# A change to a kernel

A Trainium2 kernel in Tile for eight cores. Each change is traced through the code before it is run; then its result is given, and at the end why.

## The inputs

From the reference program:

~~~python
kernel_name = 'mk_xattn_ffn_d2_seqx_r4_96589d'
~~~

The reference program's inputs, by name, type and shape, before any split over the cores:

~~~text
x: bfloat16 [4, 1024, 256]
ctx_1024: bfloat16 [4, 77, 256]
L0_xattn_Wq: bfloat16 [256, 256]
L0_xattn_bq: bfloat16 [256]
L0_xattn_Wk: bfloat16 [256, 256]
L0_xattn_bk: bfloat16 [256]
L0_xattn_Wv: bfloat16 [256, 256]
L0_xattn_bv: bfloat16 [256]
L0_xattn_Wo: bfloat16 [256, 256]
L0_xattn_bo: bfloat16 [256]
L0_ffn_gate: bfloat16 [256, 8]
L0_ffn_W1: bfloat16 [8, 256, 512]
L0_ffn_b1: bfloat16 [8, 512]
L0_ffn_W2: bfloat16 [8, 512, 256]
L0_ffn_b2: bfloat16 [8, 256]
L1_xattn_Wq: bfloat16 [256, 1024]
L1_xattn_Wk: bfloat16 [256, 1024]
L1_xattn_Wv: bfloat16 [256, 1024]
L1_xattn_Wo: bfloat16 [1024, 256]
L1_xattn_bo: bfloat16 [256]
L1_xattn_q_gamma: bfloat16 [64]
L1_xattn_q_beta: bfloat16 [64]
L1_xattn_k_gamma: bfloat16 [64]
L1_xattn_k_beta: bfloat16 [64]
L1_ffn_gate_w: bfloat16 [8, 256]
L1_ffn_w1: bfloat16 [8, 256, 1024]
L1_ffn_b1: bfloat16 [8, 1024]
L1_ffn_w2: bfloat16 [8, 1024, 256]
L1_ffn_b2: bfloat16 [8, 256]
~~~

## The kernel

This version passes the check below. Parts that the changes do not touch are left out, as marked.

~~~python
import concourse.bass as bass
import concourse.tile as tile
from concourse import mybir, replica_groups
from concourse.libnrt import PhysicalAddress
from contextlib import ExitStack
ACT = mybir.ActivationFunctionType
ALU = mybir.AluOpType
AX = mybir.AxisListType
F32 = mybir.dt.float32
BF = mybir.dt.bfloat16
GROUP = [list(range(8))]
def input_shard_spec():
    return {
        "x": (("core_a", "core_b"), "hbm", None),
        "ctx_1024": (("core_a", "core_b"), None, None),
    }
class Task:
    def __init__(self, gen, prio, after=(), lat=0.0):
        self.gen, self.prio, self.after, self.lat = gen, prio, list(after), lat
        self.ready, self.done = 0.0, None
def run_tasks(tasks):
    now = 0.0
    left = list(tasks)
    while left:
        best, soon = None, None
        for k in left:
            if any(a.done is None for a in k.after):
                continue
            r = max([k.ready] + [a.done + k.lat for a in k.after])
            if r <= now and (best is None or k.prio < best.prio):
                best = k
            if soon is None or r < soon:
                soon = r
        if best is None:
            now = soon
            continue
        try:
            pe, lat = next(best.gen)
            now += pe
            best.ready = now + lat
        except StopIteration:
            best.done = max(now, best.ready)
            left.remove(best)
def kernel(tc, ins, outs):
    nc = tc.nc
    out = outs[0]
    V, S, G, T = nc.vector, nc.scalar, nc.gpsimd, nc.tensor
    P = 128
    SC = 77
    with ExitStack() as es:
        cst = es.enter_context(tc.sbuf_pool(name="cst", bufs=1))
        wk = es.enter_context(tc.sbuf_pool(name="wk", bufs=2))
        xp = es.enter_context(tc.sbuf_pool(name="xp", bufs=4))
        hp = es.enter_context(tc.sbuf_pool(name="hp", bufs=3))
        p1 = es.enter_context(tc.psum_pool(name="p1", bufs=4))
        p2 = es.enter_context(tc.psum_pool(name="p2", bufs=2))
        pid = nc.partition_id()
        def loadw(name, src, shape, eng=nc.sync):
            t = cst.tile(shape, BF, name=name)
            eng.dma_start(out=t[:], in_=src)
            return t
        kd = "(k p) n -> p k n"
        ident = cst.tile([P, P], BF, name="ident")
        G.memset(ident[:], 0.0)
        G.affine_select(out=ident[:], in_=ident[:], compare_op=ALU.not_equal, fill=1.0, base=0,
                        pattern=[[-1, P]], channel_multiplier=1)
        xr = cst.tile([P, 4, 256], BF, name="xr", tag="xr")
        xv = ins["x"][0].rearrange("(h p t) d -> h p t d", h=2, t=2)
        nc.sync.dma_start(out=xr[:, 0:2], in_=xv[0])
        ctx = cst.tile([SC, 256], BF, name="ctx")
        nc.scalar.dma_start(out=ctx[:], in_=ins["ctx_1024"][0])
        nc.sync.dma_start(out=xr[:, 2:4], in_=xv[1])
        wk0 = loadw("wk0", ins["L0_xattn_Wk"].rearrange(kd, p=P), [P, 2, 256])
        wq0 = loadw("wq0", ins["L0_xattn_Wq"].rearrange(kd, p=P), [P, 2, 256])
        wv0 = loadw("wv0", ins["L0_xattn_Wv"].rearrange(kd, p=P), [P, 2, 256])
        rowa = cst.tile([4, P], BF, name="rowa")
        r2 = "(a b) -> a b"
        nc.sync.dma_start(out=rowa[0:2, :], in_=ins["L0_xattn_bq"].rearrange(r2, b=P))
        nc.sync.dma_start(out=rowa[2:4, :], in_=ins["L0_xattn_bk"].rearrange(r2, b=P))
        brow = cst.tile([P, 3, 256], BF, name="brow")
# ... lines 81 to 85 left out
        rows = cst.tile([104, P], BF, name="rows")
# ... lines 87 to 92 left out
        b2p = cst.tile([P, 2, 256], BF, name="b2p")
        V.memset(b2p[:], 0.0)
        g1r = cst.tile([P, 256], BF, name="g1r")
        V.memset(g1r[:], 0.0)
        nc.sync.dma_start(out=g1r[0:8, :], in_=ins["L1_ffn_gate_w"][:, :])
        wv1 = loadw("wv1", ins["L1_xattn_Wv"].rearrange(kd, p=P), [P, 2, 1024])
        wo0 = loadw("wo0", ins["L0_xattn_Wo"].rearrange(kd, p=P), [P, 2, 256])
        g0 = loadw("g0", ins["L0_ffn_gate"].rearrange(kd, p=P), [P, 2, 8])
        nc.sync.dma_start(out=b2p[0:8, 0, :], in_=ins["L0_ffn_b2"][:, :])
        nc.sync.dma_start(out=b2p[0:8, 1, :], in_=ins["L1_ffn_b2"][:, :])
        w10 = cst.tile([P, 8, 2, 512], BF, name="w10", tag="A")
        w20 = cst.tile([P, 8, 4, 256], BF, name="w20", tag="B")
        def load_ffn0(e):
            nc.sync.dma_start(out=w10[:, e:e + 2], in_=ins["L0_ffn_W1"][e:e + 2].rearrange("e (k p) n -> p e k n", p=P))
            nc.sync.dma_start(out=w20[:, e:e + 2], in_=ins["L0_ffn_W2"][e:e + 2].rearrange("e (k p) n -> p e k n", p=P))
        load_ffn0(0)
        w11 = cst.tile([P, 8, 2, 1024], BF, name="w11")
        w21 = cst.tile([P, 8, 8, 256], BF, name="w21")
        nhalf = cst.tile([P, 16], F32, name="nhalf")
        V.memset(nhalf[:], -0.5)
        ones = cst.tile([P, P], BF, name="ones")
        V.memset(ones[:], 1.0)
        mk8 = cst.tile([P, 8], BF, name="mk8")
        V.memset(mk8[:], 1.0)
        G.affine_select(out=mk8[:], in_=mk8[:], compare_op=ALU.is_ge, fill=0.0, base=0,
                        pattern=[[-16, 8]], channel_multiplier=1)
        G.affine_select(out=mk8[:], in_=mk8[:], compare_op=ALU.is_ge, fill=0.0, base=15,
                        pattern=[[16, 8]], channel_multiplier=-1)
        def rstd(var_ap, np_, n, scale=1.0, name="rs"):
            v = wk.tile([P, 16], F32, name=name + "v", tag="rsv", bufs=3)
            r = wk.tile([P, 16], F32, name=name, tag="rs", bufs=3)
            V.tensor_scalar(out=v[0:np_, 0:n], in0=var_ap, scalar1=scale, scalar2=1e-5, op0=ALU.mult, op1=ALU.add)
            G.tensor_tensor(out=r[0:np_, 0:n], in0=v[0:np_, 0:n], in1=nhalf[0:np_, 0:n], op=ALU.pow)
            return r
        def ln_half(xh, xT, name, xn=None):
            mv = wk.tile([P, 2, 2], F32, name="mv", tag="mv")
            for i in range(2):
                st = wk.tile([P, 6], F32, name="st", tag="st")
                V.bn_stats(out=st[:], in_=xh[:, i, :])
                V.bn_aggr(out=mv[:, i, :], in_=st[:])
            rs = rstd(mv[:, :, 1], P, 2)
            if xn is None:
                xn = wk.tile([P, 2, 256], BF, name="xn", tag="xn")
            for i in range(2):
                V.tensor_scalar(out=xn[:, i, :], in0=xh[:, i, :], scalar1=mv[:, i, 0:1],
                                scalar2=rs[:, i:i + 1], op0=ALU.subtract, op1=ALU.mult)
            yield 0.0, 3.0
            pt = p1.tile([P, 2, 256], BF, name="pt", tag="a")
            for k in range(2):
                for i in range(2):
                    T.transpose(pt[:, k, i * P:(i + 1) * P], xn[:, i, k * P:(k + 1) * P], ident[:])
            S.copy(out=xT[:], in_=pt[:])
            yield 0.25, 0.8
        def drain(g):
            for _ in g:
                pass
        blockA = ExitStack()
        stat = cst.tile([P, 2, 10], F32, name="stat")
        V.memset(stat[:], 1.0)
        peer = cst.tile([P, 2, 10], F32, name="peer")
        ccA = blockA.enter_context(tc.collective(replica_groups=GROUP, alternate_barrier_sems=True, shared_outs=[peer[:]], sems=1))
        xT0 = [wk.tile([P, 2, 256], BF, name=f"xT0{h}", tag="xT", bufs=4) for h in range(2)]
        lg = [ln_half(xr[:, 2 * h:2 * h + 2], xT0[h], "a0") for h in range(2)]
        next(lg[0])
        pc = p1.tile([P, 4], BF, name="pc", tag="a")
        T.transpose(pc[:], rowa[:], ident[0:4, 0:4])
        cols0 = cst.tile([P, 4], F32, name="cols0")
        pcx = p1.tile([P, 2, 80], BF, name="pcx", tag="a")
        for k in range(2):
            T.transpose(pcx[:, k, 0:SC], ctx[:, k * P:(k + 1) * P], ident[0:SC, 0:SC])
        cT = cst.tile([P, 2, SC], BF, name="cT")
        S.copy(out=cT[:], in_=pcx[:, :, 0:SC])
        S.copy(out=cols0[:], in_=pc[:])
        S.mul(out=cols0[:, 0:2], in_=cols0[:, 0:2], mul=0.25)
        next(lg[0])
        next(lg[1])
        cTr = cst.tile([P, 2, 17, SC], BF, name="cTr", tag="cTr")
        kbd = cst.tile([P, 2, 8, SC], BF, name="kbd", tag="kbd")
        for j in range(2):
            pk = p1.tile([P, SC], F32, name="pk", tag="a")
            for k in range(2):
                T.matmul(pk[:], lhsT=wk0[:, k, j * P:(j + 1) * P], rhs=cT[:, k, :], start=k == 0, stop=k == 1)
            kT = wk.tile([P, SC], BF, name="kT", tag="kT")
# ... lines 176 to 181 left out
        M = cst.tile([P, 10, 16], F32, name="M")
        G.memset(M[:], 1.0)
        G.affine_select(out=M[:], in_=M[:], compare_op=ALU.is_ge, fill=0.0, base=0,
                        pattern=[[128, 10], [-77, 16]], channel_multiplier=1)
        G.affine_select(out=M[:], in_=M[:], compare_op=ALU.is_ge, fill=0.0, base=76,
                        pattern=[[-128, 10], [77, 16]], channel_multiplier=-1)
        qT = wk.tile([P, 2, 512], BF, name="qT0", tag="tT", bufs=3)
        for j in range(2):
            pq = p1.tile([P, 512], F32, name="pq", tag="a")
# ... lines 191 to 195 left out
        NR = [128, 128, 128, 128, 104]
        E0a = cst.tile([P, 2, 5, 512], BF, name="E0", tag="Z")
        E0 = [E0a[:, j] for j in range(2)]
        for j in range(2):
            for t in range(5):
                n = NR[t]
                c = j * 5 + t
                ps = p1.tile([P, 512], F32, name="ps", tag="a")
# ... lines 204 to 212 left out
        for arm in tc.SwitchCoreId([mybir.EngineType.Pool], n=128):
# ... lines 214 to 218 left out
        with tc.manual_schedule(engines={mybir.EngineType.SP}):
            V.tensor_copy(out=w10[0:1, 2, 0, 0:1], in_=peer[0:1, 0, 0:1])
            load_ffn0(2)
            wq1 = loadw("wq1", ins["L1_xattn_Wq"].rearrange(kd, p=P), [P, 2, 1024])
            load_ffn0(4)
            load_ffn0(6)
            wo1 = loadw("wo1", ins["L1_xattn_Wo"].rearrange(kd, p=P), [P, 8, 256])
            for e in range(8):
                nc.sync.dma_start(out=w11[:, e], in_=ins["L1_ffn_w1"][e].rearrange("(k p) n -> p k n", p=P))
                nc.sync.dma_start(out=w21[:, e], in_=ins["L1_ffn_w2"][e].rearrange("(k p) n -> p k n", p=P))
        vbd = cst.tile([P, 2, 5, P], BF, name="vbd")
        G.memset(vbd[:, :, 4, :], 0.0)
        for t in range(5):
            n = NR[t]
            pv = p1.tile([P, 256], F32, name="pv", tag="a")
# ... lines 234 to 240 left out
        gm = cst.tile([P, 10], F32, name="gm")
        V.tensor_tensor(out=gm[:], in0=stat[:, 0], in1=peer[:, 0], op=ALU.min)
        dd = cst.tile([P, 2, 10], F32, name="dd")
        V.tensor_tensor(out=dd[:, 0], in0=gm[:], in1=stat[:, 0], op=ALU.subtract)
        V.tensor_tensor(out=dd[:, 1], in0=gm[:], in1=peer[:, 0], op=ALU.subtract)
        S.activation(out=dd[:], in_=dd[:], func=ACT.Exp)
        den = cst.tile([P, 2, 10], F32, name="den")
        V.tensor_tensor(out=den[:, 0], in0=dd[:, 0], in1=stat[:, 1], op=ALU.mult)
        V.tensor_tensor(out=den[:, 1], in0=dd[:, 1], in1=peer[:, 1], op=ALU.mult)
        V.tensor_tensor(out=den[:, 0], in0=den[:, 0], in1=den[:, 1], op=ALU.add)
        V.reciprocal(out=den[:, 0], in_=den[:, 0])
        V.tensor_tensor(out=dd[:, 0], in0=dd[:, 0], in1=den[:, 0], op=ALU.mult)
        for j in range(2):
            V.tensor_tensor(out=vbd[:, j], in0=vbd[:, j], in1=dd[:, 0, j * 5:j * 5 + 5, None].broadcast_to((P, 5, P)), op=ALU.mult)
        aT0 = wk.tile([P, 2, 512], BF, name="aT0", tag="tT", bufs=3)
        for j in range(2):
            pa_ = p1.tile([P, 512], F32, name="pa", tag="a")
# ... lines 258 to 264 left out
        x1 = [xp.tile([P, 2, 256], F32, name=f"x1{h}", tag="xs") for h in range(2)]
        for h in range(2):
            po = p1.tile([P, 2, 256], F32, name="po", tag="a")
# ... lines 268 to 273 left out
        kbd1 = cst.tile([P, 8, 2, SC], BF, name="kbd1", tag="kbd")
        G.memset(kbd1[:], 0.0)
        NT1 = [128] * 9 + [80]
        lo = [(i * P) // SC for i in range(10)]
        hi = [min(15, (i * P + 127) // SC) for i in range(10)]
        vbd1 = cst.tile([P, 10, 3, 65], BF, name="vbd1")
        cols = cst.tile([P, 104], F32, name="cols")
        g1 = cst.tile([P, 2, 8], BF, name="g1")
        def ctx_side():
            pc = p1.tile([P, 104], BF, name="pc1", tag="a")
            T.transpose(pc[:], rows[:], ident[0:104, 0:104])
            S.copy(out=cols[:], in_=pc[:])
            S.mul(out=cols[:, 98:100], in_=cols[:, 98:100], mul=0.125)
            pg = p1.tile([P, 2, P], BF, name="pg", tag="a")
            for k in range(2):
                T.transpose(pg[:, k, :], g1r[:, k * P:(k + 1) * P], ident[:])
            V.tensor_copy(out=g1[:], in_=pg[:, :, 0:8])
            yield 0.1, 0.2
            kn = wk.tile([P, 16, 64], BF, name="kn", tag="qn")
            kc = hp.tile([SC, 16, 64], BF, name="kc", tag="h")
            ksq = wk.tile([SC, 16, 64], BF, name="ksq", tag="sq", bufs=1)
            km = cst.tile([SC, 16], F32, name="km")
            pk1 = [p1.tile([SC, 512], F32, name="pk1", tag="a") for _ in range(2)]
            for n in range(2):
                for k in range(2):
                    T.matmul(pk1[n][:], lhsT=cT[:, k, :], rhs=wk1[:, k, n * 512:(n + 1) * 512], start=k == 0, stop=k == 1)
            for n in range(2):
                hv = pk1[n][:].rearrange("p (h d) -> p h d", d=64)
                m_ = km[:, n * 8:n * 8 + 8]
                V.reduce_sum(out=m_, in_=hv, axis=AX.X)
                V.tensor_scalar(out=m_, in0=m_, scalar1=1.0 / 64, scalar2=None, op0=ALU.mult)
                V.tensor_tensor(out=kc[:, n * 8:n * 8 + 8], in0=hv, in1=m_[:, :, None].broadcast_to((SC, 8, 64)), op=ALU.subtract)
            S.activation(out=ksq[:], in_=kc[:], func=ACT.Square)
            ks = cst.tile([SC, 16], F32, name="ks")
            V.reduce_sum(out=ks[:], in_=ksq[:], axis=AX.X)
            krs = rstd(ks[:], SC, 16, scale=1.0 / 64, name="krs")
            V.tensor_tensor(out=kn[0:SC], in0=kc[:], in1=krs[0:SC, :, None].broadcast_to((SC, 16, 64)), op=ALU.mult)
            for i in range(10):
                n, nh = NT1[i], hi[i] - lo[i] + 1
                pv = p1.tile([P, 3, 64], F32, name="pv1", tag="a")
                for k in range(2):
                    T.matmul(pv[0:n, 0:nh, :], lhsT=cTr[:, k].rearrange("p h s -> p (h s)")[:, i * P:i * P + n],
                             rhs=wv1[:, k, lo[i] * 64:(hi[i] + 1) * 64], start=k == 0, stop=k == 1)
                G.tensor_copy(out=vbd1[:, i, 0:nh, 64], in_=M[:, i, lo[i]:hi[i] + 1])
                V.tensor_tensor(out=vbd1[0:n, i, 0:nh, 0:64], in0=pv[0:n, 0:nh, :],
                                in1=M[0:n, i, lo[i]:hi[i] + 1, None].broadcast_to((n, nh, 64)), op=ALU.mult)
                yield 0.2, 0.1
            pkt = p1.tile([P, 8, SC + 1], BF, name="pkt", tag="a")
            for c in range(8):
                T.transpose(pkt[:, c, 0:SC], kn[0:SC].rearrange("p h d -> p (h d)")[:, c * P:(c + 1) * P], ident[0:SC, 0:SC])
            for hh in range(2):
                r = slice(hh * 64, hh * 64 + 64)
                S.activation(out=kbd1[r, :, hh, :], in_=pkt[r, :, 0:SC], func=ACT.Identity,
                             bias=cols[r, 99:100], scale=cols[r, 98:99])
            yield 0.5, 1.0
            for k in range(2):
                wm = wk.tile([P, 16], F32, name="wm", tag="wm")
                wv = wq1[:, k, :].rearrange("p (h d) -> p h d", h=16)
                V.reduce_sum(out=wm[:], in_=wv, axis=AX.X)
                V.tensor_scalar(out=wm[:], in0=wm[:], scalar1=1.0 / 64, scalar2=None, op0=ALU.mult)
                G.tensor_tensor(out=wv, in0=wv, in1=wm[:, :, None].broadcast_to((P, 16, 64)), op=ALU.subtract)
                yield 0.0, 1.5
        gb = [cst.tile([P, 2, P], BF, name=f"gb{h}") for h in range(2)]
        for h in range(2):
            G.memset(gb[h][:], 0.0)
        def softmax_gate(xT, g):
            pl = p1.tile([P, 2, 8], F32, name="pl", tag="a")
            for i in range(2):
                for k in range(2):
                    T.matmul(pl[:, i, :], lhsT=xT[:, k, i * P:(i + 1) * P], rhs=g[:, k, :], start=k == 0, stop=k == 1)
            m8 = wk.tile([P, 2, 8], F32, name="m8", tag="m8")
            for i in range(2):
                V.max(out=m8[:, i, :], in_=pl[:, i, :])
            pr_ = wk.tile([P, 2, 8], F32, name="prb", tag="prb")
            V.tensor_tensor(out=pr_[:], in0=pl[:], in1=m8[:, :, 0:1].broadcast_to((P, 2, 8)), op=ALU.subtract)
            S.activation(out=pr_[:], in_=pr_[:], func=ACT.Exp)
            return pl, m8, pr_
        def gates0(xT, h, Gt):
            pl, m8, pr_ = softmax_gate(xT, g0)
            mk = wk.tile([P, 2, 8], F32, name="mk0", tag="mk0")
            V.tensor_tensor(out=mk[:], in0=pl[:], in1=m8[:, :, 1:2].broadcast_to((P, 2, 8)), op=ALU.is_ge)
            sm = wk.tile([P, 2], F32, name="sm", tag="sm")
# ... lines 356 to 364 left out
        gTs = [cst.tile([P, 2, P], BF, name=f"gT{h}") for h in range(2)]
        def expert_cols(h):
            pgt = p1.tile([P, 2, P], BF, name="pgt", tag="a")
            for i in range(2):
                T.transpose(pgt[:, i, :], gb[h][:, i, :], ident[:])
            S.copy(out=gTs[h][:], in_=pgt[:])
        def prelude0(h):
            yield from ln_half(x1[h], xT1[h], "f")
            gates0(xT1[h], h, G0[h])
            yield 0.2, 2.5
            expert_cols(h)
            yield 0.15, 0.5
            pb = p1.tile([P, 2, 256], F32, name="pb", tag="a")
            for i in range(2):
                T.matmul(pb[:, i, :], lhsT=gTs[h][:, i, :], rhs=b2p[:, 0, :], start=True, stop=True)
            V.tensor_tensor(out=x2[h][:], in0=pb[:], in1=x1[h][:], op=ALU.add)
            yield 0.25, 0.3
        def ffn(xTs, h_, w1, w2, cb, nh, Gt, accs):
            xT, acc = xTs[h_], accs[h_]
            prev = None
            py = None
            for e in range(9):
                ht = hp.tile([P, nh, 256], BF, name="h", tag="h") if e < 8 else None
                for i2 in range(4 if e == 8 else max(4, nh // 2)):
                    if e < 8 and i2 < nh // 2:
                        ph = p2.tile([P, 2, 256], F32, name="ph", tag="up")
                        for u in range(2):
                            i = i2 * 2 + u
                            for k in range(2):
                                T.matmul(ph[:, u, :], lhsT=w1[:, e, k, i * P:(i + 1) * P], rhs=xT[:, k, :], start=k == 0, stop=k == 1)
                        for u in range(2):
                            i = i2 * 2 + u
                            S.activation(out=ht[:, i, :], in_=ph[:, u, :], func=ACT.Relu, bias=cols[:, cb + e * nh + i:cb + e * nh + i + 1])
                        yield 0.46, 0.0
                    if prev is not None:
                        pe_, ph_ = prev
                        i, part = i2 // 2, i2 % 2
                        if i2 == 0:
                            py = p2.tile([P, 2, 256], F32, name="py", tag="dn")
                        for k in range(part * nh // 2, (part + 1) * nh // 2):
                            T.matmul(py[:, i, :], lhsT=ph_[:, k, i * P:(i + 1) * P], rhs=w2[:, pe_, k, :], start=k == 0, stop=k == nh - 1)
                        if part == 1:
                            V.scalar_tensor_tensor(out=acc[:, i, :], in0=py[:, i, :], scalar=Gt[:, i, pe_:pe_ + 1], in1=acc[:, i, :],
                                                   op0=ALU.mult, op1=ALU.add)
                        yield 0.11 * nh / 2, 0.0
                prev = (e, ht)
        HB = [(0, 6), (6, 12), (12, 16)]
        def attn1(h_, i, lat):
            xh, xT2_ = x2[h_], xT2[h_]
            if i == 0:
                yield from ln_half(xh, xT2_, "a1")
            qn = wk.tile([P, 16, 64], BF, name="qn", tag="qn")
            sq = wk.tile([P, 16, 64], BF, name="sq", tag="sq", bufs=1)
            qv = wk.tile([P, 16], F32, name="qv", tag="qv")
            pqs = []
            for n in range(2):
                pq = p1.tile([P, 8, 64], F32, name="pq1", tag="a")
                for k in range(2):
                    T.matmul(pq[:], lhsT=xT2_[:, k, i * P:(i + 1) * P], rhs=wq1[:, k, n * 512:(n + 1) * 512], start=k == 0, stop=k == 1)
                S.activation(out=sq[:, n * 8:n * 8 + 8], in_=pq[:], func=ACT.Square)
                V.reduce_sum(out=qv[:, n * 8:n * 8 + 8], in_=sq[:, n * 8:n * 8 + 8], axis=AX.X)
                pqs.append(pq)
            qrs = rstd(qv[:], P, 16, scale=1.0 / 64, name="qrs")
            for n in range(2):
                V.tensor_tensor(out=qn[:, n * 8:n * 8 + 8], in0=pqs[n][:], in1=qrs[:, n * 8:n * 8 + 8, None].broadcast_to((P, 8, 64)), op=ALU.mult)
            yield 1.0, 6.5 * lat
            pqt = p1.tile([P, 8, P], BF, name="pqt", tag="a")
            for c in range(8):
                T.transpose(pqt[:, c, :], qn[:].rearrange("p h d -> p (h d)")[:, c * P:(c + 1) * P], ident[:])
            qTt = wk.tile([P, 8, P], BF, name="qTt", tag="tT", bufs=3)
            S.activation(out=qTt[:], in_=pqt[:], func=ACT.Identity, bias=cols[:, 97:98], scale=cols[:, 96:97])
            yield 0.5, 1.3 * lat
            E = wk.tile([P, 16, SC], BF, name="E", tag="E")
            mx = wk.tile([P, 16], F32, name="mxh", tag="mxh")
            for (h0, h1) in HB:
                nh = h1 - h0
                psc = p1.tile([P, 6, SC], F32, name="psc", tag="a")
                for c in range(h0 // 2, h1 // 2):
                    T.matmul(psc[:, c * 2 - h0:c * 2 - h0 + 2, :], lhsT=qTt[:, c, :], rhs=kbd1[:, c], start=True, stop=True)
                V.reduce_max(out=mx[:, h0:h1], in_=psc[:, 0:nh, :], axis=AX.X)
                sc = wk.tile([P, 6, SC], F32, name="sc", tag="sc", bufs=3)
                V.tensor_tensor(out=sc[:, 0:nh], in0=psc[:, 0:nh, :], in1=mx[:, h0:h1, None].broadcast_to((P, nh, SC)), op=ALU.subtract)
                S.activation(out=E[:, h0:h1, :], in_=sc[:, 0:nh], func=ACT.Exp)
                yield 0.3, 0.1
            yield 0.0, 2.2 * lat
            ET = wk.tile([P, 10, P], BF, name="ET", tag="ET")
            Ef = E[:].rearrange("p h s -> p (h s)")
            for (a, b) in ((0, 5), (5, 10)):
                pet = p1.tile([P, 5, P], BF, name="pet", tag="a")
# ... lines 454 to 458 left out
                else:
                    S.copy(out=ET[:, a:b - 1, :], in_=pet[:, 0:b - a - 1, :])
                    S.copy(out=ET[0:nlast, b - 1, :], in_=pet[0:nlast, b - a - 1, :])
                yield 0.3, 0.1
            yield 0.0, 1.0 * lat
            an = wk.tile([P, 16, 64], BF, name="an", tag="qn")
            rc = wk.tile([P, 16], F32, name="rc", tag="rc")
# ... lines 466 to 468 left out
            for h in range(16):
                if h == HB[bi][0]:
                    pav = p1.tile([P, 6, 65], F32, name="pav", tag="a")
# ... lines 472 to 484 left out
            pat = p1.tile([P, 8, P], BF, name="pat", tag="a")
            for c in range(8):
                T.transpose(pat[:, c, :], an[:].rearrange("p h d -> p (h d)")[:, c * P:(c + 1) * P], ident[:])
            aT = wk.tile([P, 8, P], BF, name="aT", tag="tT", bufs=3)
            S.copy(out=aT[:], in_=pat[:])
            yield 0.5, 1.3 * lat
            po = p1.tile([P, 256], F32, name="po1", tag="a")
            for k in range(8):
# ... lines 493 to 497 left out
            def __init__(self, make):
                self.make = make
            def __missing__(self, k):
                self[k] = self.make(k)
                return self[k]
        def half_T(n):
            return Lazy(lambda h: wk.tile([P, 2, 256], BF, name=f"{n}{h}", tag="xT", bufs=4))
        def half_x(n):
            return Lazy(lambda h: xp.tile([P, 2, 256], F32, name=f"{n}{h}", tag="xs"))
        xT1, xT2, xT3 = half_T("xT1"), half_T("xT2"), half_T("xT3")
        x2, x3 = half_x("x2"), half_x("x3")
        G0 = [cst.tile([P, 2, 8], F32, name=f"G0{h}") for h in range(2)]
        P0 = [Task(prelude0(h), 1 + 0.1 * h) for h in range(2)]
        C = Task(ctx_side(), 3)
        F0 = [Task(ffn(xT1, h, w10, w20, 0, 4, G0[h], x2), 10 + h, [P0[h]]) for h in range(2)]
        A1 = []
        for h in range(2):
            t0 = Task(attn1(h, 0, 1.2), 2 + 0.1 * h, [F0[h], C] + ([A1[0][0]] if h else []), lat=0.4)
            t1 = Task(attn1(h, 1, 1.2), 2.05 + 0.1 * h, [F0[h], C] + ([A1[0][1]] if h else []), lat=4.5)
            A1.append((t0, t1))
        NB, NO = 11, 3
        F16 = mybir.dt.float16
        I32 = mybir.dt.int32
        ixp = cst.tile([P, NB * P + 512], F16, name="ixp", tag="cTr")
        iota = ixp[:, 0:NB * P]
        posB = ixp[:, NB * P:]
        idf = cst.tile([P, P], F16, name="idf")
        i8 = cst.tile([P, 8], F32, name="i8")
        c8 = cst.tile([P, 2, 8], F32, name="c8")
        pcol = cst.tile([P, NB], F32, name="pcol")
        xn3 = cst.tile([P, 4, 256], BF, name="xn3", tag="xr")
        mk1_ = cst.tile([P, 4, 8], F32, name="mk1_")
        rk = cst.tile([P, 4, 8], F32, name="rk")
        rka = cst.tile([P, 4, 8], F32, name="rka")
        cb = cst.tile([P, 2, 8], BF, name="cb")
        cn = cst.tile([P, 2, 2, 8], F32, name="cn")
        wtok = cst.tile([P, 4], F32, name="wtok")
        late = {}
        def consts1():
            G.iota(iota, pattern=[[1, NB * P]], base=0, channel_multiplier=0, allow_small_or_imprecise_dtypes=True)
            G.iota(i8[:], pattern=[[1, 8]], base=0, channel_multiplier=0, allow_small_or_imprecise_dtypes=True)
            G.iota(c8[:, 0, :], pattern=[[P, 8]], base=0, channel_multiplier=0, allow_small_or_imprecise_dtypes=True)
            G.iota(c8[:, 1, :], pattern=[[-P, 8]], base=896, channel_multiplier=0, allow_small_or_imprecise_dtypes=True)
            G.iota(pcol[:], pattern=[[P, NB]], base=0, channel_multiplier=1, allow_small_or_imprecise_dtypes=True)
            G.tensor_copy(out=idf[:], in_=ident[:])
            for h in range(2):
                G.memset(gb[h][:], 0.0)
            tri = cst.tile([P, P], BF, name="tri")
            G.affine_select(out=tri[:], in_=ones[:], compare_op=ALU.is_ge, fill=0.0, base=-1,
                            pattern=[[1, P]], channel_multiplier=-1)
            late["tri"] = tri
            ltm = cst.tile([P, 15], F32, name="ltm")
            G.memset(ltm[:], 0.0)
            G.memset(ltm[:, 0:7], 1.0)
            lt = cst.tile([P, 8], F32, name="lt")
            G.tensor_copy(out=lt[:], in_=ltm[:, bass.ds(7 - pid, 8)])
            late["lt"] = lt
            cum = cst.tile([P, 4, 16], F32, name="cum")
            G.memset(cum[:], 0.0)
            late["cum"] = cum
            yield 0.0, 0.0
        def open_late():
            cev = cst.tile([P, 8, 8], F32, name="cev")
            a = cst.tile([P, 8, 4, 256], BF, name="allf", tag="B")
            G.memset(a[:], 0.0)
            late["cev"], late["allf"] = cev, a
            late["cc"] = es.enter_context(tc.collective(replica_groups=GROUP, alternate_barrier_sems=True,
                                                        shared_outs=[cev[:], a[:]], sems=5))
            yield 0.0, 0.0
        def prelude1(h):
            yield from ln_half(x3[h], xT3[h], "f", xn3[:, 2 * h:2 * h + 2])
            r = slice(2 * h, 2 * h + 2)
            pl, m8, pr_ = softmax_gate(xT3[h], g1)
            ix = wk.tile([P, 2, 8], mybir.dt.uint32, name="ix", tag="ix")
            for i in range(2):
                V.max_index(out=ix[:, i, :], in_max=m8[:, i, :], in_values=pl[:, i, :])
            ixf = wk.tile([P, 2], F32, name="ixf", tag="ixf")
            V.tensor_copy(out=ixf[:], in_=ix[:, :, 0])
            V.tensor_tensor(out=mk1_[:, r], in0=i8[:, None, :].broadcast_to((P, 2, 8)),
                            in1=ixf[:, :, None].broadcast_to((P, 2, 8)), op=ALU.is_equal)
            late["pr", h] = pr_
            V.tensor_tensor(out=cb[:, h], in0=mk1_[:, 2 * h], in1=mk1_[:, 2 * h + 1], op=ALU.add)
            yield 0.2, 1.0
            pcn = p1.tile([P, 2, 8], F32, name="pcn", tag="a")
            T.matmul(pcn[:, 0], lhsT=late["tri"][:], rhs=cb[:, h], start=True, stop=True)
            T.matmul(pcn[:, 1], lhsT=ones[:], rhs=cb[:, h], start=True, stop=True)
            V.tensor_copy(out=cn[:, h], in_=pcn[:])
            if h == 0:
                V.tensor_copy(out=rk[:, 0], in_=cn[:, 0, 0])
            else:
                V.tensor_tensor(out=rk[:, 2], in0=cn[:, 1, 0], in1=cn[:, 0, 1], op=ALU.add)
            V.tensor_tensor(out=rk[:, 2 * h + 1], in0=rk[:, 2 * h], in1=mk1_[:, 2 * h], op=ALU.add)
            V.tensor_tensor(out=rka[:, r], in0=rk[:, r], in1=c8[:, None, 0, :].broadcast_to((P, 2, 8)), op=ALU.add)
            yield 0.1, 0.5
        def route():
            cum = late["cum"]
            nt = cst.tile([P, 8], F32, name="nt")
            V.tensor_tensor(out=nt[:], in0=cn[:, 0, 1], in1=cn[:, 1, 1], op=ALU.add)
            nb = cst.tile([P, 8], F32, name="nb")
# ... lines 597 to 601 left out
            dv = cst.tile([P, 8], F32, name="dv")
            V.scalar_tensor_tensor(out=dv[:], in0=cum[:, 3, 7:15], scalar=128.0, in1=c8[:, 1, :], op0=ALU.mult, op1=ALU.add)
            ge = cst.tile([P, 4, 8], F32, name="ge")
# ... lines 605 to 608 left out
            pos = cst.tile([P, 4], F32, name="pos")
            V.reduce_sum(out=pos[:], in_=ge[:], axis=AX.X)
            py_ = cst.tile([P, 4 * NB * P + NB * 256], BF, name="py_", tag="A")
            PG = py_[:, 0:4 * NB * P].rearrange("p (t s) -> p t s", t=4)
# ... lines 613 to 616 left out
            eo = cst.tile([P, NO], F32, name="eo")
            tmp = cst.tile([P, NO, 8], F32, name="tmp")
# ... lines 619 to 621 left out
            ei = cst.tile([P, NO], I32, name="ei")
            V.tensor_scalar(out=ei[:], in0=eo[:], scalar1=7.0, scalar2=None, op0=ALU.min)
            late["ei"] = ei
            posh = cst.tile([P, 4], F16, name="posh")
# ... lines 626 to 628 left out
        zz = cst.tile([P, P], BF, name="zz")
        G.memset(zz[:], 0.0)
        bo = cst.tile([P, NO, 8], F32, name="bo")
        stage = {}
        def load_over(j):
            ei = late["ei"]
            ev = nc.values_load(ei[0:1, j:j + 1], engines=[mybir.EngineType.SP, mybir.EngineType.Pool], min_val=0, max_val=7)
            s1 = cst.tile([P, 2, 1024], BF, name=f"s1{j}", tag=["wk1", "wq1", "wk1"][j])
            s2 = cst.tile([P, 8, 256], BF, name=f"s2{j}", tag=["wv1", "wo1", "wv1"][j])
            nc.sync.dma_start(out=s1[:], in_=ins["L1_ffn_w1"][bass.ds(ev, 1)].rearrange("e (k p) n -> p (e k) n", p=P))
            nc.sync.dma_start(out=s2[:], in_=ins["L1_ffn_w2"][bass.ds(ev, 1)].rearrange("e (k p) n -> p (e k) n", p=P))
            G.tensor_copy(out=bo[:, j, :], in_=cols[:, 32:96].rearrange("p (e i) -> p e i", e=8)[:, bass.ds(ev, 1), :].rearrange("p e i -> p (e i)"))
            stage[j] = (s1, s2)
        def sparse_ffn():
            PG, y = late["PG"], late["y"]
            xs = cst.tile([P, 2, NB * P], BF, name="xs", tag="Z")
            n_ = 0
            for (a, b) in ((0, 4), (4, 8), (8, 11)):
                for k in range(2):
                    pg_ = p1.tile([P, 512], F32, name="pgx", tag="a")
# ... lines 649 to 659 left out
            ppos = p1.tile([P, 512], F32, name="ppos", tag="a")
# ... lines 661 to 664 left out
            acc = [p1.tile([P, 2, 256], F32, name=f"acc{u}", tag="a") for u in range(2)]
# ... lines 666 to 671 left out
            def back(blk, last):
                PT = wk.tile([P, 512], BF, name="PT", tag="PT")
                V.tensor_scalar(out=PT[:], in0=posB, scalar1=pcol[:, blk:blk + 1], scalar2=None, op0=ALU.is_equal)
                for t in range(4):
                    T.matmul(acc[t // 2][:, t % 2, :], lhsT=PT[:, t * P:(t + 1) * P], rhs=y[:, blk, :], start=False, stop=last and t % 2 == 1)
            def down(blk, ht):
                w2 = w21[:, blk] if blk < 8 else stage[blk - 8][1]
                py = p2.tile([P, 256], F32, name="pyb", tag="dn")
                for k in range(8):
                    T.matmul(py[:], lhsT=ht[:, k, :], rhs=w2[:, k, :], start=k == 0, stop=k == 7)
                V.tensor_copy(out=y[:, blk, :], in_=py[:])
            prev, prev2 = None, None
            for blk in order:
# ... lines 685 to 687 left out
                ht = hp.tile([P, 8, P], BF, name="hs", tag="h")
                for q in range(2):
                    ph = p2.tile([P, 4, P], F32, name="phs", tag="up")
# ... lines 691 to 713 left out
        def count():
            cc, cev = late["cc"], late["cev"]
            cnt = cst.tile([P, 8], F32, name="cnt")
            V.tensor_tensor(out=cnt[:], in0=cn[:, 0, 1], in1=cn[:, 1, 1], op=ALU.add)
            inc = cc.remote_dma_broadcast_einops(cev[:], cnt[:], remote_sem=cc.sems[0], repeat="R p f -> S p R f")
            cc.wait_inc(cc.sems[0], inc, acquire=[cev[:]], expected_ns=20000)
            yield 0.0, 20.0
            V.tensor_tensor(out=cev[:], in0=cev[:], in1=late["lt"][:, :, None].broadcast_to((P, 8, 8)), op=ALU.mult)
            offs = cst.tile([P, 8], F32, name="offs")
            V.reduce_sum(out=offs[:], in_=cev[:].rearrange("p r e -> p e r"), axis=AX.X)
            kk = cst.tile([P, 4, 8], F32, name="kk")
            V.tensor_tensor(out=kk[:], in0=rk[:], in1=offs[:, None, :].broadcast_to((P, 4, 8)), op=ALU.add)
            V.tensor_scalar(out=kk[:], in0=kk[:], scalar1=640.0, scalar2=None, op0=ALU.is_lt)
            V.tensor_tensor(out=kk[:], in0=kk[:], in1=mk1_[:], op=ALU.mult)
            kp = cst.tile([P, 4], F32, name="kp")
            V.reduce_sum(out=kp[:], in_=kk[:], axis=AX.X)
            V.tensor_tensor(out=wtok[:], in0=wtok[:], in1=kp[:], op=ALU.mult)
            yield 0.0, 0.1
        def side1(h):
            V.reduce_sum(out=wtok[:, 2 * h:2 * h + 2], in_=late["pr", h][:], axis=AX.X)
            V.reciprocal(out=wtok[:, 2 * h:2 * h + 2], in_=wtok[:, 2 * h:2 * h + 2])
            V.tensor_copy(out=gb[h][:, :, 0:8], in_=mk1_[:, 2 * h:2 * h + 2])
            expert_cols(h)
            yield 0.1, 0.1
        def send(t):
            a, cc = late["allf"], late["cc"]
            V.scalar_tensor_tensor(out=a[:, 0, t, :], in0=late["acc"][t // 2][:, t % 2, :], scalar=wtok[:, t:t + 1], in1=x3[t // 2][:, t % 2, :],
                                   op0=ALU.mult, op1=ALU.add)
            for arm in tc.SwitchCoreId([mybir.EngineType.Pool], n=128):
                me = arm.logical % 8
                base = arm.logical - me
                root = me_of[base]
                if me:
                    m = replica_groups.get_dma_mask_from_physical(arm.pa.phys, root.phys)
                    cc.remote_dma(a[:, me, t, :], a[:, 0, t, :], remote_sem=cc.sems[1 + t],
                                  pid=root.pnc, routing_id=root.rid, dma_engine_mask=m)
                else:
                    tot = sum(replica_groups.get_dma_mask_from_physical(me_of[base + r].phys, arm.pa.phys).bit_count() for r in range(1, 8))
                    cc.wait_inc(cc.sems[1 + t], tot, acquire=[a[:, :, t, :]])
            nc.sync.dma_start(out=out[:, :, :].rearrange("b (c h p t) d -> h t p (b c) d", c=2, h=2, t=2)[t // 2][t % 2],
                              in_=a[:, :, t, :])
            yield 0.0, 0.0
        K1 = Task(consts1(), 4, [F0[0], C])
        P1 = [Task(prelude1(h), 1 + 0.1 * h, [*A1[h], K1], lat=0.4) for h in range(2)]
        OL = Task(open_late(), 0, [F0[1]])
        RT = Task(route(), 1.3, [*P1, OL])
        FF = Task(sparse_ffn(), 12, [RT])
        SI = [Task(side1(h), 6, [P1[h]]) for h in range(2)]
        FF.after += SI
        CN = Task(count(), 7, [RT, OL, *SI])
        SD = [Task(send(t), 20 + t, [FF, CN]) for t in range(4)]
        run_tasks([*P0, C, *F0, *A1[0], *A1[1], K1, *P1, OL, RT, CN, FF, *SI, *SD])
~~~

## The check

Each version is built for the chip and then run in the instruction-level simulator with its race detector on. The run must end, and the outputs must be finite and agree with the reference within bounds. A version can fail by a data race, a semaphore race, a deadlock, NaN or inf, wrong values, a read of memory that it has not written, or a refusal by the build. The simulator fills memory that was never written with NaN and refuses most reads of bytes that still belong to an earlier tile. Tile gives a tile its slot at its first write; tiles of one tag take their slots in the order in which the code first writes them, while other ready work may be reordered; a deadlock over slots is found when the kernel is built. The race detector takes semaphore waits and drains, with what follows from them, as order. Queue order serves between TensorE's matmuls and transposes, except in the row-tile case below; on another engine it does not order a compute instruction's write after an earlier compute instruction's read, whatever the distance. It also counts as data races, when nothing orders them, two engines on one PSUM bank and 32-partition quadrant, reads included; two matmuls from different row tiles of one tiling mode into one bank and quadrant; and two Pool instructions in which different Q7 cores both read or both write the same 16 partitions, the cores being counted from each operand's start partition. A wait on an engine's compute instruction covers its earlier compute instructions. Most reads of SBUF or PSUM bytes last written under another tensor's name are refused, padding included.

## Change 1, to the kernel above

~~~diff
--- before.py
+++ after.py
@@ -70,9 +70,13 @@
         ctx = cst.tile([SC, 256], BF, name="ctx")
         nc.scalar.dma_start(out=ctx[:], in_=ins["ctx_1024"][0])
         nc.sync.dma_start(out=xr[:, 2:4], in_=xv[1])
-        wk0 = loadw("wk0", ins["L0_xattn_Wk"].rearrange(kd, p=P), [P, 2, 256])
-        wq0 = loadw("wq0", ins["L0_xattn_Wq"].rearrange(kd, p=P), [P, 2, 256])
-        wv0 = loadw("wv0", ins["L0_xattn_Wv"].rearrange(kd, p=P), [P, 2, 256])
+        w0 = cst.tile([P, 4, 2, 256], BF, name="w0", tag="W0")
+        wk0 = w0[:, 0]
+        nc.sync.dma_start(out=wk0, in_=ins["L0_xattn_Wk"].rearrange(kd, p=P))
+        wq0 = w0[:, 1]
+        nc.sync.dma_start(out=wq0, in_=ins["L0_xattn_Wq"].rearrange(kd, p=P))
+        wv0 = w0[:, 2]
+        nc.sync.dma_start(out=wv0, in_=ins["L0_xattn_Wv"].rearrange(kd, p=P))
         rowa = cst.tile([4, P], BF, name="rowa")
         r2 = "(a b) -> a b"
         nc.sync.dma_start(out=rowa[0:2, :], in_=ins["L0_xattn_bq"].rearrange(r2, b=P))
@@ -96,7 +100,8 @@
         V.memset(g1r[:], 0.0)
         nc.sync.dma_start(out=g1r[0:8, :], in_=ins["L1_ffn_gate_w"][:, :])
         wv1 = loadw("wv1", ins["L1_xattn_Wv"].rearrange(kd, p=P), [P, 2, 1024])
-        wo0 = loadw("wo0", ins["L0_xattn_Wo"].rearrange(kd, p=P), [P, 2, 256])
+        wo0 = w0[:, 3]
+        nc.sync.dma_start(out=wo0, in_=ins["L0_xattn_Wo"].rearrange(kd, p=P))
         g0 = loadw("g0", ins["L0_ffn_gate"].rearrange(kd, p=P), [P, 2, 8])
         nc.sync.dma_start(out=b2p[0:8, 0, :], in_=ins["L0_ffn_b2"][:, :])
         nc.sync.dma_start(out=b2p[0:8, 1, :], in_=ins["L1_ffn_b2"][:, :])
@@ -146,6 +151,13 @@
         def drain(g):
             for _ in g:
                 pass
+        wrm = wk.tile([P, 512], BF, name="wrm", tag="tT", bufs=2)
+        V.memset(wrm[:], 0.0)
+        def warm(n):
+            pw = p2.tile([P, 512], F32, name="pw", tag="up")
+            for _ in range(n):
+                T.matmul(pw[:], lhsT=wrm[:, 0:P], rhs=wrm[:], start=True, stop=True)
+        warm(9)
         blockA = ExitStack()
         stat = cst.tile([P, 2, 10], F32, name="stat")
         V.memset(stat[:], 1.0)
@@ -185,7 +197,7 @@
                         pattern=[[128, 10], [-77, 16]], channel_multiplier=1)
         G.affine_select(out=M[:], in_=M[:], compare_op=ALU.is_ge, fill=0.0, base=76,
                         pattern=[[-128, 10], [77, 16]], channel_multiplier=-1)
-        qT = wk.tile([P, 2, 512], BF, name="qT0", tag="tT", bufs=3)
+        qT = wk.tile([P, 2, 512], BF, name="qT0", tag="tT", bufs=2)
         for j in range(2):
             pq = p1.tile([P, 512], F32, name="pq", tag="a")
             for h in range(2):
@@ -219,14 +231,15 @@
         with tc.manual_schedule(engines={mybir.EngineType.SP}):
             V.tensor_copy(out=w10[0:1, 2, 0, 0:1], in_=peer[0:1, 0, 0:1])
             load_ffn0(2)
-            wq1 = loadw("wq1", ins["L1_xattn_Wq"].rearrange(kd, p=P), [P, 2, 1024])
             load_ffn0(4)
             load_ffn0(6)
+            wq1 = loadw("wq1", ins["L1_xattn_Wq"].rearrange(kd, p=P), [P, 2, 1024])
             wo1 = loadw("wo1", ins["L1_xattn_Wo"].rearrange(kd, p=P), [P, 8, 256])
             for e in range(8):
                 nc.sync.dma_start(out=w11[:, e], in_=ins["L1_ffn_w1"][e].rearrange("(k p) n -> p k n", p=P))
                 nc.sync.dma_start(out=w21[:, e], in_=ins["L1_ffn_w2"][e].rearrange("(k p) n -> p k n", p=P))
-        vbd = cst.tile([P, 2, 5, P], BF, name="vbd")
+        warm(8)
+        vbd = cst.tile([P, 2, 5, P], BF, name="vbd", tag="vbd")
         G.memset(vbd[:, :, 4, :], 0.0)
         for t in range(5):
             n = NR[t]
@@ -252,7 +265,7 @@
         V.tensor_tensor(out=dd[:, 0], in0=dd[:, 0], in1=den[:, 0], op=ALU.mult)
         for j in range(2):
             V.tensor_tensor(out=vbd[:, j], in0=vbd[:, j], in1=dd[:, 0, j * 5:j * 5 + 5, None].broadcast_to((P, 5, P)), op=ALU.mult)
-        aT0 = wk.tile([P, 2, 512], BF, name="aT0", tag="tT", bufs=3)
+        aT0 = wk.tile([P, 2, 512], BF, name="aT0", tag="tT", bufs=2)
         for j in range(2):
             pa_ = p1.tile([P, 512], F32, name="pa", tag="a")
             for t in range(5):
@@ -276,22 +289,28 @@
         NT1 = [128] * 9 + [80]
         lo = [(i * P) // SC for i in range(10)]
         hi = [min(15, (i * P + 127) // SC) for i in range(10)]
-        vbd1 = cst.tile([P, 10, 3, 65], BF, name="vbd1")
+        vbd1 = cst.tile([P, 10, 3, 65], BF, name="vbd1", tag="vbd")
+        bk = cst.tile([P, 16, SC], F32, name="bk", tag="W0")
+        brep = cst.tile([P, P], BF, name="brep")
+        sel2 = cst.tile([P, 2], BF, name="sel2")
+        G.memset(sel2[:], 0.0)
+        G.memset(sel2[0:64, 0:1], 1.0)
+        G.memset(sel2[64:128, 1:2], 1.0)
+        HB = [(0, 6), (6, 12), (12, 16)]
         cols = cst.tile([P, 104], F32, name="cols")
         g1 = cst.tile([P, 2, 8], BF, name="g1")
+        pc = p1.tile([P, 104], BF, name="pc1", tag="a")
+        T.transpose(pc[:], rows[:], ident[0:104, 0:104])
+        S.copy(out=cols[:], in_=pc[:])
+        S.mul(out=cols[:, 98:100], in_=cols[:, 98:100], mul=0.125)
+        pg = p1.tile([P, 2, P], BF, name="pg", tag="a")
+        for k in range(2):
+            T.transpose(pg[:, k, :], g1r[:, k * P:(k + 1) * P], ident[:])
+        V.tensor_copy(out=g1[:], in_=pg[:, :, 0:8])
         def ctx_side():
-            pc = p1.tile([P, 104], BF, name="pc1", tag="a")
-            T.transpose(pc[:], rows[:], ident[0:104, 0:104])
-            S.copy(out=cols[:], in_=pc[:])
-            S.mul(out=cols[:, 98:100], in_=cols[:, 98:100], mul=0.125)
-            pg = p1.tile([P, 2, P], BF, name="pg", tag="a")
-            for k in range(2):
-                T.transpose(pg[:, k, :], g1r[:, k * P:(k + 1) * P], ident[:])
-            V.tensor_copy(out=g1[:], in_=pg[:, :, 0:8])
-            yield 0.1, 0.2
-            kn = wk.tile([P, 16, 64], BF, name="kn", tag="qn")
+            kn = wk.tile([P, 16, 64], BF, name="kn", tag="an")
             kc = hp.tile([SC, 16, 64], BF, name="kc", tag="h")
-            ksq = wk.tile([SC, 16, 64], BF, name="ksq", tag="sq", bufs=1)
+            ksq = hp.tile([SC, 16, 64], BF, name="ksq", tag="h")
             km = cst.tile([SC, 16], F32, name="km")
             pk1 = [p1.tile([SC, 512], F32, name="pk1", tag="a") for _ in range(2)]
             for n in range(2):
@@ -326,6 +345,13 @@
                 S.activation(out=kbd1[r, :, hh, :], in_=pkt[r, :, 0:SC], func=ACT.Identity,
                              bias=cols[r, 99:100], scale=cols[r, 98:99])
             yield 0.5, 1.0
+            V.tensor_copy(out=brep[:], in_=cols[:, 97:98].broadcast_to((P, P)))
+            for (h0, h1) in HB:
+                pb_ = p1.tile([P, 6, SC], F32, name="pbk", tag="a")
+                for c in range(h0 // 2, h1 // 2):
+                    T.matmul(pb_[:, c * 2 - h0:c * 2 - h0 + 2, :], lhsT=brep[:], rhs=kbd1[:, c], start=True, stop=True)
+                S.copy(out=bk[:, h0:h1], in_=pb_[:, 0:h1 - h0, :])
+            yield 0.6, 0.0
             for k in range(2):
                 wm = wk.tile([P, 16], F32, name="wm", tag="wm")
                 wv = wq1[:, k, :].rearrange("p (h d) -> p h d", h=16)
@@ -408,42 +434,47 @@
                                                    op0=ALU.mult, op1=ALU.add)
                         yield 0.11 * nh / 2, 0.0
                 prev = (e, ht)
-        HB = [(0, 6), (6, 12), (12, 16)]
+        qTh, qrs = {}, {}
+        def attn1_q(h):
+            yield from ln_half(x2[h], xT2[h], "a1")
+            qT1 = wk.tile([P, 8, 256], BF, name="qT1", tag="qT1", bufs=1)
+            pss = p1.tile([P, 2, 16], F32, name="pss", tag="a")
+            for c2 in range(4):
+                pq = p1.tile([P, 2, 256], F32, name="pq1", tag="a")
+                for u in range(2):
+                    c = c2 * 2 + u
+                    for k in range(2):
+                        T.matmul(pq[:, u, :], lhsT=wq1[:, k, c * P:(c + 1) * P], rhs=xT2[h][:, k, :], start=k == 0, stop=k == 1)
+                sq = wk.tile([P, 2, 256], BF, name="sq", tag="sq", bufs=3)
+                S.activation(out=sq[:], in_=pq[:], func=ACT.Square)
+                S.activation(out=qT1[:, c2 * 2:c2 * 2 + 2, :], in_=pq[:], func=ACT.Copy, scale=cols[:, 96:97])
+                yield 0.5, 0.0
+                for u in range(2):
+                    c = c2 * 2 + u
+                    for i in range(2):
+                        T.matmul(pss[:, i, c * 2:c * 2 + 2], lhsT=sq[:, u, i * P:(i + 1) * P], rhs=sel2[:], start=True, stop=True)
+                yield 0.2, 0.0
+            v = wk.tile([P, 2, 16], F32, name="qvar", tag="qvar")
+            r = wk.tile([P, 2, 16], F32, name="qrs", tag="qrs")
+            V.tensor_scalar(out=v[:], in0=pss[:], scalar1=1.0 / 64, scalar2=1e-5, op0=ALU.mult, op1=ALU.add)
+            for i in range(2):
+                G.tensor_tensor(out=r[:, i], in0=v[:, i], in1=nhalf[:], op=ALU.pow)
+            qTh[h], qrs[h] = qT1, r
+            yield 0.0, 3.0
         def attn1(h_, i, lat):
-            xh, xT2_ = x2[h_], xT2[h_]
-            if i == 0:
-                yield from ln_half(xh, xT2_, "a1")
-            qn = wk.tile([P, 16, 64], BF, name="qn", tag="qn")
-            sq = wk.tile([P, 16, 64], BF, name="sq", tag="sq", bufs=1)
-            qv = wk.tile([P, 16], F32, name="qv", tag="qv")
-            pqs = []
-            for n in range(2):
-                pq = p1.tile([P, 8, 64], F32, name="pq1", tag="a")
-                for k in range(2):
-                    T.matmul(pq[:], lhsT=xT2_[:, k, i * P:(i + 1) * P], rhs=wq1[:, k, n * 512:(n + 1) * 512], start=k == 0, stop=k == 1)
-                S.activation(out=sq[:, n * 8:n * 8 + 8], in_=pq[:], func=ACT.Square)
-                V.reduce_sum(out=qv[:, n * 8:n * 8 + 8], in_=sq[:, n * 8:n * 8 + 8], axis=AX.X)
-                pqs.append(pq)
-            qrs = rstd(qv[:], P, 16, scale=1.0 / 64, name="qrs")
-            for n in range(2):
-                V.tensor_tensor(out=qn[:, n * 8:n * 8 + 8], in0=pqs[n][:], in1=qrs[:, n * 8:n * 8 + 8, None].broadcast_to((P, 8, 64)), op=ALU.mult)
-            yield 1.0, 6.5 * lat
-            pqt = p1.tile([P, 8, P], BF, name="pqt", tag="a")
-            for c in range(8):
-                T.transpose(pqt[:, c, :], qn[:].rearrange("p h d -> p (h d)")[:, c * P:(c + 1) * P], ident[:])
-            qTt = wk.tile([P, 8, P], BF, name="qTt", tag="tT", bufs=3)
-            S.activation(out=qTt[:], in_=pqt[:], func=ACT.Identity, bias=cols[:, 97:98], scale=cols[:, 96:97])
-            yield 0.5, 1.3 * lat
+            xh, qTt, rs = x2[h_], qTh[h_], qrs[h_]
             E = wk.tile([P, 16, SC], BF, name="E", tag="E")
             mx = wk.tile([P, 16], F32, name="mxh", tag="mxh")
             for (h0, h1) in HB:
                 nh = h1 - h0
                 psc = p1.tile([P, 6, SC], F32, name="psc", tag="a")
                 for c in range(h0 // 2, h1 // 2):
-                    T.matmul(psc[:, c * 2 - h0:c * 2 - h0 + 2, :], lhsT=qTt[:, c, :], rhs=kbd1[:, c], start=True, stop=True)
-                V.reduce_max(out=mx[:, h0:h1], in_=psc[:, 0:nh, :], axis=AX.X)
+                    T.matmul(psc[:, c * 2 - h0:c * 2 - h0 + 2, :], lhsT=qTt[:, c, i * P:(i + 1) * P], rhs=kbd1[:, c], start=True, stop=True)
                 sc = wk.tile([P, 6, SC], F32, name="sc", tag="sc", bufs=3)
-                V.tensor_tensor(out=sc[:, 0:nh], in0=psc[:, 0:nh, :], in1=mx[:, h0:h1, None].broadcast_to((P, nh, SC)), op=ALU.subtract)
+                V.tensor_tensor(out=sc[:, 0:nh], in0=psc[:, 0:nh, :], in1=rs[:, i, h0:h1, None].broadcast_to((P, nh, SC)), op=ALU.mult)
+                G.tensor_tensor(out=sc[:, 0:nh], in0=sc[:, 0:nh], in1=bk[:, h0:h1], op=ALU.add)
+                V.reduce_max(out=mx[:, h0:h1], in_=sc[:, 0:nh], axis=AX.X)
+                V.tensor_tensor(out=sc[:, 0:nh], in0=sc[:, 0:nh], in1=mx[:, h0:h1, None].broadcast_to((P, nh, SC)), op=ALU.subtract)
                 S.activation(out=E[:, h0:h1, :], in_=sc[:, 0:nh], func=ACT.Exp)
                 yield 0.3, 0.1
             yield 0.0, 2.2 * lat
@@ -461,7 +492,7 @@
                     S.copy(out=ET[0:nlast, b - 1, :], in_=pet[0:nlast, b - a - 1, :])
                 yield 0.3, 0.1
             yield 0.0, 1.0 * lat
-            an = wk.tile([P, 16, 64], BF, name="an", tag="qn")
+            an = wk.tile([P, 16, 64], BF, name="an", tag="an")
             rc = wk.tile([P, 16], F32, name="rc", tag="rc")
             pav = None
             b0 = None
@@ -485,7 +516,7 @@
             pat = p1.tile([P, 8, P], BF, name="pat", tag="a")
             for c in range(8):
                 T.transpose(pat[:, c, :], an[:].rearrange("p h d -> p (h d)")[:, c * P:(c + 1) * P], ident[:])
-            aT = wk.tile([P, 8, P], BF, name="aT", tag="tT", bufs=3)
+            aT = wk.tile([P, 8, P], BF, name="aT", tag="tT", bufs=2)
             S.copy(out=aT[:], in_=pat[:])
             yield 0.5, 1.3 * lat
             po = p1.tile([P, 256], F32, name="po1", tag="a")
@@ -508,13 +539,15 @@
         x2, x3 = half_x("x2"), half_x("x3")
         G0 = [cst.tile([P, 2, 8], F32, name=f"G0{h}") for h in range(2)]
         P0 = [Task(prelude0(h), 1 + 0.1 * h) for h in range(2)]
-        C = Task(ctx_side(), 3)
+        C = Task(ctx_side(), 3, P0)
         F0 = [Task(ffn(xT1, h, w10, w20, 0, 4, G0[h], x2), 10 + h, [P0[h]]) for h in range(2)]
-        A1 = []
+        A1, AQ = [], []
         for h in range(2):
-            t0 = Task(attn1(h, 0, 1.2), 2 + 0.1 * h, [F0[h], C] + ([A1[0][0]] if h else []), lat=0.4)
-            t1 = Task(attn1(h, 1, 1.2), 2.05 + 0.1 * h, [F0[h], C] + ([A1[0][1]] if h else []), lat=4.5)
-            A1.append((t0, t1))
+            tq = Task(attn1_q(h), 2 + 0.1 * h, [F0[h], C] + (A1[0] if h else []), lat=0.4)
+            t0 = Task(attn1(h, 0, 1.2), 2.03 + 0.1 * h, [tq])
+            t1 = Task(attn1(h, 1, 1.2), 2.05 + 0.1 * h, [tq], lat=1.5)
+            AQ.append(tq)
+            A1.append([t0, t1])
         NB, NO = 11, 3
         F16 = mybir.dt.float16
         I32 = mybir.dt.int32
@@ -559,7 +592,6 @@
         def open_late():
             cev = cst.tile([P, 8, 8], F32, name="cev")
             a = cst.tile([P, 8, 4, 256], BF, name="allf", tag="B")
-            G.memset(a[:], 0.0)
             late["cev"], late["allf"] = cev, a
             late["cc"] = es.enter_context(tc.collective(replica_groups=GROUP, alternate_barrier_sems=True,
                                                         shared_outs=[cev[:], a[:]], sems=5))
@@ -739,7 +771,7 @@
             a, cc = late["allf"], late["cc"]
             V.scalar_tensor_tensor(out=a[:, 0, t, :], in0=late["acc"][t // 2][:, t % 2, :], scalar=wtok[:, t:t + 1], in1=x3[t // 2][:, t % 2, :],
                                    op0=ALU.mult, op1=ALU.add)
-            for arm in tc.SwitchCoreId([mybir.EngineType.Pool], n=128):
+            for arm in tc.SwitchCoreId([mybir.EngineType.Pool, mybir.EngineType.SP], n=128):
                 me = arm.logical % 8
                 base = arm.logical - me
                 root = me_of[base]
@@ -750,8 +782,8 @@
                 else:
                     tot = sum(replica_groups.get_dma_mask_from_physical(me_of[base + r].phys, arm.pa.phys).bit_count() for r in range(1, 8))
                     cc.wait_inc(cc.sems[1 + t], tot, acquire=[a[:, :, t, :]])
-            nc.sync.dma_start(out=out[:, :, :].rearrange("b (c h p t) d -> h t p (b c) d", c=2, h=2, t=2)[t // 2][t % 2],
-                              in_=a[:, :, t, :])
+                    nc.sync.dma_start(out=out[:, :, :].rearrange("b (c h p t) d -> h t p (b c) d", c=2, h=2, t=2)[t // 2][t % 2],
+                                      in_=a[:, :, t, :])
             yield 0.0, 0.0
         K1 = Task(consts1(), 4, [F0[0], C])
         P1 = [Task(prelude1(h), 1 + 0.1 * h, [*A1[h], K1], lat=0.4) for h in range(2)]
@@ -762,4 +794,4 @@
         FF.after += SI
         CN = Task(count(), 7, [RT, OL, *SI])
         SD = [Task(send(t), 20 + t, [FF, CN]) for t in range(4)]
-        run_tasks([*P0, C, *F0, *A1[0], *A1[1], K1, *P1, OL, RT, CN, FF, *SI, *SD])
+        run_tasks([*P0, C, *F0, *AQ, *A1[0], *A1[1], K1, *P1, OL, RT, CN, FF, *SI, *SD])
~~~

### Trace

1. The diff, in order.
- `wk0`, `wq0`, `wv0`, `wo0` become slices of `w0` [P,4,2,256] BF, tag "W0".
- `wrm` (tag "tT", `bufs=2`) and `warm(n)` (p2 tag "up") are new, called with 9 and 8. `qT0`, `aT0` and `aT` also drop to `bufs=2`.
- The `wq1` load moves behind `load_ffn0(6)`.
- `vbd` and `vbd1` share a tag; `bk` takes tag "W0"; `brep` and `sel2` are new.
- The `cols` and `g1` preparation leaves `ctx_side`; `kn` takes tag "an"; `ksq` goes to hp tag "h".
- `ctx_side` gains the `bk` matmuls. `attn1_q` replaces the head of `attn1`; scores are scaled and biased afterwards.
- Task dependencies change, with a new list `AQ`.
- `G.memset(a[:], 0.0)` goes; the output DMA moves into the root's arm, with SP among the switch engines.

2. `w0` and `bk`. `wk0 = w0[:, 0]` is [P,2,256], so `wk0[:, k, j * P:(j + 1) * P]` keeps its meaning. Index 3 is filled by the `wo0` DMA. The four weights take 4096 bytes; `bk` takes 16*77*4 = 4928, so the slot is 4928. `bk` is first written in `ctx_side` by `S.copy(out=bk[:, h0:h1], ...)`, emitted after the layer-0 attention that reads `wo0`. The three ranges (0,6), (6,12), (12,16) cover all 16 heads, so no unwritten head is read.

3. Tag "tT" with two slots. First writes run `wrm`, `qT0`, `aT0`, then the `aT` tiles. Can `aT0` wait on a read that waits on it? It needs `wrm` or `qT0` released. The last read of `wrm` is in `warm(8)`, emitted before `aT0` and dependent only on the memset. `qT0` feeds scores ahead of `aT0`. The ring moves. `pw` is one 2 KiB bank, written and never read, by TensorE only.

4. Tag "h", three slots: `kc`, `ksq` and the `ht` tiles. Could four be live? Running the scheduler: both preludes yield at 0; `P0[0]` finishes at 7.95. `F0[0]` takes one step to 8.41, writing part of `ht` for e=0. `P0[1]` then ends and `C` starts at priority 3. Its first step, up to the first `yield 0.2, 0.1`, holds `kc`, `ksq` and all their readers. Live tiles are `ht`, `kc`, `ksq`, exactly three. The next `ht` takes a slot freed by operations that do not depend on it.

5. `wq1` arrives later. Its readers are the centring on V and G in the last steps of `ctx_side`, then `attn1_q`. The loads ahead of it fill `w10` and `w20`, which are first tenants, so SP has no wait there that depends on `wq1`. It only delays `C`.

6. `sel2`. `G.memset(sel2[64:128, 1:2], 1.0)` starts at partition 64, so core 0 serves partitions 64 to 79 there, while in `G.memset(sel2[:], 0.0)` core 4 serves them. Both write column 1. The Trainium skill's GPSIMD page says consecutive Pool instructions are no barrier between cores, and asks for a semaphore wait where one reads partitions that a different core wrote in the preceding one. Tile tracks this write-after-write on overlapping bytes of one tile and generates all semaphores, so the overlap has a recorded dependency. The middle memset covers partitions 0 to 63 only, from start 0, so its cores match the first memset. For these two memsets, a wait that Tile emits for that edge is enough.

7. The arithmetic of `attn1_q`. For chunk c, `pq[:, u]` is [128 head dims, 256 tokens]: heads 2c and 2c+1. `sel2` sums partitions 0–63 and 64–127 into `pss[:, i, c * 2:c * 2 + 2]`; c=0 writes columns 0:2, c=7 writes 14:16. Each is a lone matmul with `start=True`, so clearing has_written bits in the bank loses no sum, and old data stays, as the PSUM page states. Centred `wq1` makes the mean square the variance. Score = rs·((γq)·k) + β·k, and `bk` is β·k through `brep`. That equals the old (γ·q·rs + β)·k. Max subtraction then follows in the same order.

8. Operands. `func=ACT.Copy, scale=cols[:, 96:97]` is a per-partition fp32 scale; the skill gives scale as an immediate or a pointer operand, and no bias pointer is passed. `V.tensor_tensor` for `sc` has one PSUM input. `G.tensor_tensor` touches only `sc` and `bk`, both SBUF, from partition 0. `pow` takes [P,16] slices of `v` and `nhalf`.

9. `qT1` with `bufs=1`. `tq` for h=1 lists `A1[0]`, both tasks, so every read of the first `qT1` is emitted before the second write. `qTh[h_]` is looked up only once `tq` is done. `pss` holds one of four p1 banks while `pq` tiles turn over; each `pq` is freed by two ScalarE reads. `cols` is written inline before any `ffn` task reads it. `HB` is defined before both users. Part of `attn1` is left out and is not judged.

10. The removed memset. Who writes `a` before a read? Slot 0 is written by `V.scalar_tensor_tensor` on every core. Slots 1 to 7 are read only by the output DMA, now only in the root's `else` arm after `cc.wait_inc(..., acquire=[a[:, :, t, :]])`, and seven peers fill them. Non-root cores no longer read them, so zeros are not needed. Tag "B" was held by `w20`: could a peer's write land under the root's last `w20` read? A peer's `send` uses `wtok`, updated in `count` after the wait for all cores' counts. The root's count derives from `cn`, from `x3`, from both halves of `F0`. That chain orders it. `cev` was already in `shared_outs` with no memset.

11. The SP arm. The DMA sits after the wait in the same arm, and SP is named in the switch. Other cores leave `out` unwritten; earlier they wrote only their own slot beside zeros, so a full result was never theirs to give. How the builder balances SP semaphores over arms is not printed.

12. Space: `qT1` adds 4096, `sq` 1024, `bk` beyond the old weights 832, `brep` 256, `qvar` and `qrs` 512; "tT" returns 2048 and the shared vbd tag 2560. Net growth is about 2 KiB; the total cannot be formed from the printed lines.

13. Weighing: no fault is certain. The riskiest new access is the root's read of `a[:, 1:8, t]` without a memset, closed by `acquire=[a[:, :, t, :]]` in the same arm. Next come the `sel2` memset from partition 64 and the SP arm. The forecast is a pass.

Verdict before the run: it passes the check (chance of passing: 72 in 100).

### Result

The version passed the check.

## Why change 1 passed

A near version read memory that it had not written, or went out of bounds:

~~~text
concourse.bass_interp.WorkerFailure: Worker process crashed during simulation: 3 (exit code 1), 4 (exit code 1), 5 (exit code 1), 6 (exit code 1), 7 (exit code 1), 8 (exit code 1)
Worker 3 raised RuntimeError: Attempt to read data for sbuf tensor cols_701 (id: 65) accessed memory that's uninitialized
(The other workers' errors are in this exception's `raised`, and on stderr.)
~~~

From that version to this one:

~~~diff
--- before.py
+++ after.py
@@ -300,14 +300,13 @@
         cols = cst.tile([P, 104], F32, name="cols")
         g1 = cst.tile([P, 2, 8], BF, name="g1")
+        pc = p1.tile([P, 104], BF, name="pc1", tag="a")
+        T.transpose(pc[:], rows[:], ident[0:104, 0:104])
+        S.copy(out=cols[:], in_=pc[:])
+        S.mul(out=cols[:, 98:100], in_=cols[:, 98:100], mul=0.125)
+        pg = p1.tile([P, 2, P], BF, name="pg", tag="a")
+        for k in range(2):
+            T.transpose(pg[:, k, :], g1r[:, k * P:(k + 1) * P], ident[:])
+        V.tensor_copy(out=g1[:], in_=pg[:, :, 0:8])
         def ctx_side():
-            pc = p1.tile([P, 104], BF, name="pc1", tag="a")
-            T.transpose(pc[:], rows[:], ident[0:104, 0:104])
-            S.copy(out=cols[:], in_=pc[:])
-            S.mul(out=cols[:, 98:100], in_=cols[:, 98:100], mul=0.125)
-            pg = p1.tile([P, 2, P], BF, name="pg", tag="a")
-            for k in range(2):
-                T.transpose(pg[:, k, :], g1r[:, k * P:(k + 1) * P], ident[:])
-            V.tensor_copy(out=g1[:], in_=pg[:, :, 0:8])
-            yield 0.1, 0.2
             kn = wk.tile([P, 16, 64], BF, name="kn", tag="an")
             kc = hp.tile([SC, 16, 64], BF, name="kc", tag="h")
~~~

The line most easily broken is the new `C = Task(ctx_side(), 3, P0)`. By the printed `run_tasks`, `P0[0]` is done at 7.95 and `P0[1]` is not done until after that. `F0[0]` needs only `P0[0]`, so its first step runs at 7.95, before `C` may start; priority 3 against 10 does not help a task that is not yet eligible. That step reads `bias=cols[:, cb + e * nh + i:cb + e * nh + i + 1]`.

Here `S.copy(out=cols[:], in_=pc[:])` stands inline, before any task is run, so the write precedes the read in the code and Tile orders the read behind it. The near version kept the copy inside `ctx_side`, so the `ffn` bias read was written first and had no earlier write to depend on. Its message, "sbuf tensor cols_701 ... uninitialized", names `cols` but no instruction; of the printed readers of `cols`, that Relu activation is the first to be issued. In the kernel before the change, `C = Task(ctx_side(), 3)` had no prerequisites and wrote `cols` at time 0.

The rule comes from the code and the check: a tile that the core's own instructions fill must be written, in the order the code is run, before a read that the simulator checks, as it does most reads, this bias read among them. The same move places the write of `g1` inline.

On a chip. No chip run of this version is shown, and a pass in the simulator leaves that open.

The trace in hindsight. The forecast was right. Step 9 decided it: "`cols` is written inline before any `ffn` task reads it". Step 4 had worked out the order that makes this necessary, with `F0[0]` running from 7.95 to 8.41 before `C`, but used it only for the three "h" slots. The last step named the unwritten slots of `a` as the riskiest access and did not connect the moved `cols` block with the new prerequisite of `C`. Recounted: the 7.95 and 8.41 times, 4928 bytes for `bk`, and the net growth of about 2 KiB hold; the items that step 12 lists sum to 2112 bytes, and the dropped `qv` tag and the new `sel2`, which it does not list, lower that by about 100. The pass settles, for the simulator, the open doubts on the `sel2` memsets, the SP arm and the space total.

To carry over. When a generator task that also fills a shared tile gains a prerequisite, replay the task scheduler to see whether another reader of that tile can now be issued first, and check that the tile's write has moved ahead of it.
